# A change to a kernel

A Trainium2 kernel in Tile for eight cores. Each change is traced through the code before it is run; then its result is given, and at the end why.

## The inputs

From the reference program:

~~~python
kernel_name = 'mk_macaron_d1_jaxref_r4_376ae8'
~~~

The reference program's inputs, by name, type and shape, before any split over the cores:

~~~text
L0_attn_x: bfloat16 [4, 2048, 256]
L0_attn_Wk: bfloat16 [256, 256]
L0_attn_Wv: bfloat16 [256, 256]
L0_attn_Wr: bfloat16 [256, 256]
L0_attn_Wo: bfloat16 [256, 256]
L0_attn_time_decay: bfloat16 [256]
L0_attn_time_first: bfloat16 [256]
L0_attn_mixer_scale: bfloat16 [256]
L0_attn_Wfc: bfloat16 [1024, 256]
L0_attn_Wmlp: bfloat16 [256, 1024]
L0_attn_mlp_scale: bfloat16 [256]
L0_ffn_Wq: bfloat16 [256, 256]
L0_ffn_bq: bfloat16 [256]
L0_ffn_Wk: bfloat16 [256, 256]
L0_ffn_bk: bfloat16 [256]
L0_ffn_Wv: bfloat16 [256, 256]
L0_ffn_bv: bfloat16 [256]
L0_ffn_Wp: bfloat16 [256, 256]
L0_ffn_bp: bfloat16 [256]
L0_ffn_Wr: bfloat16 [15, 256]
L0_ffn_br: bfloat16 [15]
L0_ffn_Ws: bfloat16 [2, 256]
L0_ffn_bs: bfloat16 [2]
L0_ffn_temperature: bfloat16 [16, 1, 1]
L0_ffn_query_embedding: bfloat16 [16, 1, 16]
~~~

## The kernel

This version passes the check below. Parts that the changes do not touch are left out, as marked.

~~~python
import contextlib
import numpy as np
import concourse.bass as bass
from concourse import mybir
F32 = mybir.dt.float32
BF = mybir.dt.bfloat16
AF = mybir.ActivationFunctionType
OP = mybir.AluOpType
AX = mybir.AxisListType
ET = mybir.EngineType
GRP = [list(range(8))]
EPS = 1e-5
RMS_EPS = 1e-6
NB = 4
W = 256
LAT = 180.0
class Chain:
    def __init__(self, prio, gen=None):
        self.prio, self.gen, self.t, self.last, self.req = prio, gen, 0.0, "DVE", ("dve", 0)
class Sched:
    def __init__(self):
        self.clk = {"PE": 0.0, "ACT": 0.0, "DVE": 0.0}
        self.misc_q, self.lock, self.cur, self.gens = [0.0], None, Chain(0), []
        self.cols = 0.0
    def add(self, e, cost):
        c = self.cur
        start = max(self.clk[e], c.t + (LAT if c.last != e else (0.0 if e == "PE" else 50.0)))
        self.clk[e] = c.t = start + cost
        c.last = e
    def spawn(self, prio, gen, t=None):
        c = Chain(prio, gen)
        c.t = self.cur.t if t is None else t
        self.gens.append(c)
        self.gens.sort(key=lambda g: g.prio)
    def hold(self):
        self.lock = self.cur
    def free(self):
        self.misc_q, self.lock = [self.cur.t], None
# ... lines 39 to 52 left out
        old, self.cur = self.cur, c
# ... lines 54 to 63 left out
        self.cur = old
    def can(self, c, limit):
        t = self.start(c)
        if t is None:
            return False
        k = c.req[0]
        if k == "until":
            return True
        if k == "pe":
            return t + c.req[1] <= limit
        if k == "act":
            return t <= self.clk["ACT"] + 100
        return t <= max(self.clk["DVE"], self.clk["ACT"] - 700) + 100
    def fill(self, limit):
        go = True
        while go:
            go = False
            for c in list(self.gens):
                if self.can(c, limit):
                    self.step(c)
                    go = True
                    break
    def force(self):
        best = None
        for c in self.gens:
            t = self.start(c)
            if t is not None:
                t += 300.0 * min(c.prio, 10)
                if best is None or t < best[0]:
                    best = (t, c)
        assert best is not None, [(c.prio, c.req) for c in self.gens]
        self.step(best[1])
class Eng:
    def __init__(self, eng, name, st):
        self._e, self._n, self._st = eng, name, st
# ... lines 99 to 125 left out
def input_shard_spec():
    return {"L0_attn_x": (("core_a", "core_b"), None, None)}
def kernel(tc, ins, outs):
    nc = tc.nc
    out = outs[0]
    st = Sched()
    V, S, G, T = Eng(nc.vector, "DVE", st), Eng(nc.scalar, "ACT", st), nc.gpsimd, Eng(nc.tensor, "PE", st)
# ... lines 133 to 142 left out
    with es:
# ... lines 144 to 146 left out
        wk = es.enter_context(tc.sbuf_pool(name="wk", bufs=1))
        sm = es.enter_context(tc.sbuf_pool(name="sm", bufs=3))
        ptp = es.enter_context(tc.sbuf_pool(name="ptp", bufs=5))
        xch = es.enter_context(tc.sbuf_pool(name="xch", bufs=1))
        ps = es.enter_context(tc.psum_pool(name="ps", bufs=2))
        pacc = es.enter_context(tc.psum_pool(name="pacc", bufs=1))
        pm = es.enter_context(tc.psum_pool(name="pm", bufs=1))
        def misc(shape, dt=F32):
            return pm.tile(shape, dt, name="misc", tag="misc")
        identb = cst.tile([128, 128], BF, name="identb")
        nc.gpsimd.dma_start(out=identb[:], in_=ident_d[:, :])
        x_sb = [act.tile([128, 4, 256], BF, name=f"x_{b}") for b in range(NB)]
        def load_x(b, s):
            start = b * 512 + (par * 256 if s == 0 else (256 - par * 256))
            nc.sync.dma_start(
                out=x_sb[b][:, 2 * s:2 * s + 2, :],
                in_=x_in[0, bass.ds(start, 256), :].rearrange("(t p) d -> p t d", p=128),
            )
        def load_w(key, rows, cols, eng):
            p = min(128, rows)
            t = nat.tile([p, (rows + 127) // 128, cols], BF, name=f"n_{key}")
            eng.dma_start(out=t[:], in_=ins[key][:, :].rearrange("(c p) d -> p c d", p=p))
            return t
        def bcast(key, n, ap=None):
            t = cst.tile([128, n], BF, name=f"b_{key}")
            src = ap if ap is not None else ins[key][:]
            nc.gpsimd.dma_start(out=t[:], in_=src.partition_broadcast(128))
            return t
# ... lines 175 to 186 left out
        zT1 = [act.tile([128, 2, 512], BF, name=f"zT1_{b}") for b in range(NB)]
        qpad = act.tile([128, 2, 4, 4, 32], BF, name="qpad")
        V.memset(qpad[:], 0.0)
        wqT = cst.tile([128, 2, 256], BF, name="wqT")
        wvT = cst.tile([128, 2, 256], BF, name="wvT")
        wkT = cst.tile([128, 2, 256], BF, name="wkT")
        wp_n = load_w("L0_ffn_Wp", 256, 256, nc.sync)
        g_n = nat.tile([17, 1, 256], BF, name="g_n")
# ... lines 195 to 204 left out
        def new_kv(nm):
            o = KV()
            o.nm = nm
            o.kT = [[act.tile([128, 512], BF, name=f"kT{nm}_{g}_{b}") for b in range(NB)] for g in range(2)]
            o.v = [act.tile([128, 4, 16, 17], BF, name=f"v{nm}_{b}") for b in range(NB)]
            for b in range(NB):
                G.memset(o.v[b][:, :, :, 16:17], 1.0)
            o.qT = [None] * NB
            o.mT = [None] * NB
            return o
        kv1 = new_kv("a")
        kv2 = new_kv("b")
        bg_ = cst.tile([128, 17], BF, name="bg")
# ... lines 218 to 220 left out
        bph = cst.tile([128, 256], F32, name="bph")
        G.tensor_scalar(bph[:], bp_b[:], 0.5, 0.0, OP.mult, OP.add)
        def chan(key, nm):
            t = cst.tile([128, 2], BF, name=nm + "_h")
            nc.gpsimd.dma_start(out=t[:], in_=ins[key][:].rearrange("(c p) -> p c", p=128))
            return t
# ... lines 227 to 230 left out
        parf = cst.tile([128, 1], F32, name="parf")
        nc.sync.dma_start(out=parf[:], in_=par_d[bass.ds(pid, 1), :].rearrange("o p -> p o"))
        iot = cst.tile([128, W], F32, name="iot")
        iot_d = nc.inline_tensor(np.arange(W, dtype=np.float32)[None, :], name="iota_c")
        nc.gpsimd.dma_start(out=iot[:], in_=iot_d[0, :].partition_broadcast(128))
        part = [act.tile([128, 2, 2, 8, 17], F32, name=f"part{b}") for b in range(NB)]
        okt = cst.tile([128, 2, 8], F32, name="okt")
        G.memset(okt[:], 1.0)
        etd = cst.tile([128, 2], F32, name="etd")
        ew = cst.tile([128, 2], F32, name="ew")
        dec = cst.tile([128, 2], F32, name="dec")
        eu = cst.tile([128, 2], F32, name="eu")
        ewp = cst.tile([128, 2, W], F32, name="ewp")
        sp = cst.tile([128, 16], F32, name="sp")
        qesp = cst.tile([128, 2, 16, 16], F32, name="qesp")
        es.enter_context(tc.manual_schedule(engines={ET.PE, ET.Activation, ET.DVE}))
        done = set()
        A, D = ("act", 0), ("dve", 0)
        def P(c=430, dep=None):
            c = c * 0.62
            return ("pe", c) if dep is None else ("pe", c, dep)
        def now():
            return st.cur.t
        def until(*keys):
            return ("until", lambda: all(k in done for k in keys))
        def acquire(k):
            return ("until", lambda: k not in held)
        held = set()
        one1 = cst.tile([1, 128], BF, name="one1")
        V.memset(one1[:], 1.0)
        mhalf = cst.tile([128, 4], F32, name="mhalf")
        G.memset(mhalf[:], -0.5)
        ones = cst.tile([128, 128], BF, name="ones")
        G.memset(ones[:], 1.0)
        onec = cst.tile([128, 1], BF, name="onec")
        G.memset(onec[:], 1.0)
        def rsqrt_act(dst):
            S.activation(dst, dst, AF.Ln)
            S.activation(dst, dst, AF.Exp, scale=-0.5)
        def rsqrt_pool(dst, add):
            n = 1
            for d in dst.shape[1:]:
                n *= d
            if add:
                G.tensor_scalar(dst, dst, add, None, OP.add)
            nh = mhalf[:, 0:n] if len(dst.shape) == 2 else mhalf[:, 0:n].rearrange("p (a b) -> p a b", b=dst.shape[2])
            G.tensor_tensor(dst, dst, nh, OP.pow)
            st.cur.t, st.cur.last = st.cur.t + LAT + 165 * n + 100, "POOL"
        def stats(xt, ts, nm="b"):
            bs = sm.tile([128, 4, 6], F32, name="bst", tag="bst")
            mv = sm.tile([128, 4, 2], F32, name="bmv", tag="bmv" + nm)
            for t in ts:
                V.bn_stats(bs[:, t, :], xt[:, t, :])
            for t in ts:
                V.bn_aggr(mv[:, t, :], bs[:, t, :])
            return mv
        def apply_ln(xt, dst, mv, rs, ts):
            for t in ts:
                V.tensor_scalar(dst[:, t, :], xt[:, t, :], mv[:, t, 0:1], rs[:, t:t + 1], OP.subtract, OP.mult)
        def two(first, second, dep=None):
            yield P(430, dep)
            st.hold()
            first()
            yield P(430)
            second()
        def transp(src, dst, ts):
            n = len(ts)
            pt = misc([128, 2, n, 128], BF)
            for c in range(2):
                for i, t in enumerate(ts):
                    T.transpose(pt[:, c, i, :], src[:, t, c * 128:(c + 1) * 128], identb[:])
            V.tensor_copy(dst, pt[:].rearrange("p c t q -> p c (t q)"))
            st.free()
        def transp4(src, dst):
            pt = misc([128, 2, 4, 128], BF)
            for c in range(2):
                for t in range(4):
                    T.transpose(pt[:, c, t, :], src[:, t, c * 128:(c + 1) * 128], identb[:])
                if c == 0:
                    st.hold()
                    yield P()
            V.tensor_copy(dst, pt[:].rearrange("p c t q -> p c (t q)"))
            st.free()
        def k_mm(p, g, zT, c, lo, hi):
            T.matmul(p[:, lo:hi], lhsT=wkT[:, c, 128 * g:128 * g + 128], rhs=zT[:, c, lo:hi], start=(c == 0), stop=(c == 1))
        def k_proj(kv, b, g, zT, dep):
            yield P(430, dep)
            st.hold()
            p = misc([128, 512])
            k_mm(p, g, zT, 0, 0, 512)
            yield P()
            k_mm(p, g, zT, 1, 0, 512)
            V.tensor_copy(kv.kT[g][b][:], p[:])
            st.free()
            done.add((kv.nm, "k", b, g, 0))
            done.add((kv.nm, "k", b, g, 1))
        def v_proj(kv, b, t2, zT, dep=None):
# ... lines 328 to 344 left out
        def kv_steps(kv, b, zT, dep):
            yield from k_proj(kv, b, 0, zT, dep)
            yield from v_proj(kv, b, 0, zT, dep)
            yield from v_proj(kv, b, 1, zT, dep)
            yield from k_proj(kv, b, 1, zT, dep)
        def q_transp(dst, src):
            p = misc([128, 4, W], BF)
            for g in range(4):
                for t in range(2):
                    T.transpose(p[:, g, t * 128:(t + 1) * 128], src[:, t, g].rearrange("p j d -> p (j d)"), identb[:])
                if g == 1:
                    st.hold()
                    yield P()
            V.tensor_copy(dst, p[:])
            st.free()
        def put_q(qf):
            for e in range(2):
                V.tensor_tensor(
                    qpad[:].rearrange("p t (g e) j d -> p (t g) e j d", e=2)[:, :, e, :, 16 * e:16 * e + 16],
                    qf[:].rearrange("p t (g j e d) -> p (t g) j e d", j=4, e=2, d=16)[:, :, :, e, :],
                    qesp[:].rearrange("p t (g j e) d -> p (t g) j e d", j=4, e=2)[:, :, :, e, :], OP.add,
                )
        def q_steps(kv, b, zT, safe=False):
# ... lines 368 to 371 left out
            qf = wk.tile([128, 2, 256], F32, name="qf", tag="qf")
# ... lines 373 to 380 left out
            sq = wk.tile([128, 2, 256], F32, name="sq", tag="sq")
            V.tensor_tensor(sq[:], qf[:], qf[:], OP.mult)
            ss = sm.tile([128, 32], F32, name="ss", tag="ss")
# ... lines 384 to 397 left out
            kv.qT[b] = act.tile([128, 4, W], BF, name=f"qT{kv.nm}_{b}", tag=f"qT{b}")
            yield from q_transp(kv.qT[b][:], qpad)
            if safe:
                yield until(*[(kv.nm, "k", bb, g, s) for bb in range(NB) for g in range(2) for s in range(2)])
                mx = sm.tile([128, 2, 16, NB], F32, name="mx", tag="mx", bufs=1)
                for h in range(16):
                    g, j, e = h // 8, h % 8 // 2, h % 2
                    for t in range(2):
                        for bb in range(NB):
                            yield P()
                            p = misc([128, 512])
                            T.matmul(
                                p[:], lhsT=kv.qT[b][32 * j:32 * j + 32, 2 * g + e, t * 128:(t + 1) * 128],
                                rhs=kv.kT[g][bb][32 * j:32 * j + 32, :], start=True, stop=True,
                            )
                            V.tensor_reduce(mx[:, t, h, bb:bb + 1], p[:], axis=AX.X, op=OP.max)
                            st.free()
                yield D
                mr = sm.tile([128, 2, 16], F32, name="mr", tag="mr", bufs=1)
                V.tensor_reduce(mr[:], mx[:], axis=AX.X, op=OP.max)
                mpad = wk.tile([128, 2, 4, 4, 32], BF, name="mpad", tag="sq")
                V.memset(mpad[:], 0.0)
# ... lines 420 to 426 left out
                kv.mT[b] = wk.tile([128, 4, W], BF, name=f"mT{b}", tag=("x10", "x11", "y0", "y1")[b])
                yield from q_transp(kv.mT[b][:], mpad)
            held.discard("q")
            done.add((kv.nm, "q", b))
        def wtrans(nat_t, dst, o0, ic, n, p=128):
            pt = misc([128, n, p], BF)
            for o in range(n):
                T.transpose(pt[:, o, :], nat_t[:, o0 + o, ic * 128:(ic + 1) * 128], identb[0:p, 0:p])
            V.tensor_copy(dst, pt[:])
            st.free()
        def wtrans256(nat_t, dst4):
            pt = misc([128, 2, 2, 128], BF)
            for ic in range(2):
                for o in range(2):
                    T.transpose(pt[:, ic, o, :], nat_t[:, o, ic * 128:(ic + 1) * 128], identb[:])
            V.tensor_copy(dst4, pt[:])
            st.free()
        def o4(t):
            return t[:].rearrange("p c (o q) -> p c o q", o=2)
        part_used = {}
        def normalize(hdst, G2, src):
            rc = sm.tile([128, 2, 8], F32, name="rc", tag="rc")
            V.reciprocal(rc[:], src[:, :, :, 16])
            V.tensor_tensor(okt[:], okt[:], src[:, :, :, 16], OP.max)
            for q in range(2):
                V.tensor_tensor(
                    hdst[:, q, G2 * 128:(G2 + 1) * 128].rearrange("p (j d) -> p j d", d=16), src[:, q, :, 0:16],
                    rc[:, q, :].unsqueeze(2).to_broadcast([128, 8, 16]), OP.mult,
                )
            V.tensor_tensor(okt[:], okt[:], rc[:], OP.max)
        hts = {}
        def job(kv, qb, blocks):
            lastj = blocks[-1] == NB - 1
            def on_group(G2, acc):
                k = (kv.nm, qb, G2)
                pa = part[qb][:, G2]
                if k in part_used:
                    V.tensor_tensor(pa, acc, pa, OP.add)
                else:
                    V.tensor_copy(pa, acc)
                part_used[k] = 1
                acc_t[0] = st.cur.t
                if lastj:
                    st.spawn(-1, finish(G2))
            def finish(G2):
                yield D
                if (kv.nm, qb) not in hts:
                    hts[kv.nm, qb] = act.tile([128, 2, 256], BF, name=f"h{kv.nm}{qb}", tag=f"h{qb}")
                normalize(hts[kv.nm, qb], G2, part[qb][:, G2])
                done.add(("h" + kv.nm, qb, G2))
            keys = [(b, t) for b in blocks for t in range(4)]
            for G2 in range(2):
                for kt, (b, t) in enumerate(keys):
                    for j in range(4):
                        yield (kv, qb, G2, b, t, j, kt == 0 and j == 0, kt == len(keys) - 1 and j == 3, on_group)
        att = Chain(0)
        def ensure(keys):
            for r in keys:
                guard = 0
                while r not in done:
                    st.force()
                    guard += 1
                    assert guard < 20000, r
        def emit_qk(ch, shift):
            for (kv, qb, G2, b, t, j, first, last, fn) in ch:
                ensure([(kv.nm, "q", qb), (kv.nm, "k", b, G2, t // 2)])
            att.t, att.last = max(att.t, st.clk["PE"]), "PE"
            sc = ps.tile([128, 3, 512], F32, name="sc", tag="sc")
            for i, (kv, qb, G2, b, t, j, first, last, fn) in enumerate(ch):
                nc.tensor.matmul(
                    sc[:, i, :], lhsT=kv.kT[G2][b][32 * j:32 * j + 32, t * 128:(t + 1) * 128],
                    rhs=kv.qT[qb][32 * j:32 * j + 32, 2 * G2:2 * G2 + 2, :].rearrange("p e q -> p (e q)"),
                    start=True, stop=not shift,
                )
                if shift:
                    nc.tensor.matmul(
                        sc[:, i, :], lhsT=ones[32 * j:32 * j + 1, :],
                        rhs=kv.mT[qb][32 * j:32 * j + 1, 2 * G2:2 * G2 + 2, :].rearrange("p e q -> p (e q)"),
                        start=False, stop=True,
                    )
            st.clk["PE"] = max(st.clk["PE"], st.clk["ACT"] + LAT) + 390
            return sc, st.clk["PE"]
        cur = [None]
        acc_t = [0.0]
        live = [False]
        def new_acc():
            cur[0] = pacc.tile([128, 512], F32, name="acc", tag="acc")
        def keep_warm(n, start=False):
            for i in range(n):
                nc.tensor.matmul(cur[0][:, 272:512], lhsT=identb[:], rhs=wqT[:].rearrange("p c d -> p (c d)")[:, 0:240], start=start and i == 0, stop=False, skip_group_check=True)
                st.clk["PE"] += 126
                st.cols += 240
        def emit_av(items):
            for i, pt, (kv, qb, G2, b, t, j, first, last, fn) in items:
                ensure([(kv.nm, "v", b, t // 2)])
                if first:
                    st.clk["PE"] = max(st.clk["PE"], acc_t[0] + LAT)
                    new_acc()
                acc = cur[0][:, 0:272].rearrange("p (q h d) -> p q h d", q=2, h=8)
                live[0] = not last
                for gg in range(2):
                    h = 2 * j + gg
                    for q in range(2):
                        nc.tensor.matmul(
                            acc[:, q, h, :], lhsT=pt[:, i, gg * W + q * 128:gg * W + (q + 1) * 128],
                            rhs=kv.v[b][:, t, 8 * G2 + h, :],
                            start=(first and gg == 0 and q == 0), stop=(last and gg == 1 and q == 1),
                            skip_group_check=True,
                        )
                st.clk["PE"] += 120
                if last:
                    old, st.cur = st.cur, att
                    att.t, att.last = st.clk["PE"], "PE"
                    fn(G2, acc)
                    st.cur = old
        def run_stream(items, shift=False):
            chs = [items[i:i + 3] for i in range(0, len(items), 3)]
            scs = {0: emit_qk(chs[0], shift)}
            if len(chs) > 1:
                scs[1] = emit_qk(chs[1], shift)
            todo = []
            if not shift:
                new_acc()
                keep_warm(8, True)
                live[0] = True
            due = 0.0
            for c in range(len(chs)):
                n = len(chs[c])
                pt = ptp.tile([128, 3, 512], BF, name="pt", tag="pt")
                sc, ready = scs.pop(c)
                nc.scalar.activation(pt[:, 0:n, :], sc[:, 0:n, :], AF.Exp)
                st.clk["ACT"] = max(st.clk["ACT"], ready + LAT) + 51 + 427 * n
                if c + 2 < len(chs):
                    scs[c + 2] = emit_qk(chs[c + 2], shift)
                todo += [(i, pt, it) for i, it in enumerate(chs[c])]
                cut = len(todo)
                for k in range(1, len(todo)):
                    if todo[k][2][6] and c + 1 < len(chs):
                        cut = k
                        break
                if todo[0][2][6] and len(todo) <= 6 and c + 1 < len(chs) and acc_t[0] + LAT > st.clk["PE"] + 50:
                    cut = 0
                emit_av(todo[:cut])
                todo = todo[cut:]
                st.cols = 0.0
                limit = st.clk["ACT"] + 1331 + SLACK
                st.fill(limit)
                due = min(2400.0, due + WARM + (1200 if c % 6 == 5 else 0) - st.cols)
                if ("kv2", NB - 1) not in done and not shift and live[0] and due > 0:
                    n = min(int(due / 240 + 0.5), int((limit - st.clk["PE"]) / 126) + (2 if due > 1300 else 0))
                    keep_warm(max(0, n))
                    due -= 240 * max(0, n)
                due = max(due, 0.0)
        SLACK = 450
        WARM = 760
        sp_t = sm.tile([128, 16], F32, name="tabs", bufs=1)
        bst = sm.tile([128, 4, 6], F32, name="bst_r", bufs=1)
        mv0 = sm.tile([128, 4, 2], F32, name="bmv_r", bufs=1)
        rs0 = sm.tile([128, 4], F32, name="lrs_r", bufs=1)
        z0 = wk.tile([128, 4, 256], BF, name="z", tag="z")
        xa = x_sb[0]
        ra = ps.tile([128, 3, 1024], BF, name="sc", tag="sc")
        def wbank(k, nat_t):
            v = ra[:, k, 0:512].rearrange("p (c o q) -> p c o q", c=2, o=2)
            for ic in range(2):
                for o in range(2):
                    T.transpose(v[:, ic, o, :], nat_t[:, o, ic * 128:(ic + 1) * 128], identb[:])
            return v
        def bn(ts):
            for t in ts:
                V.bn_stats(bst[:, t, :], xa[:, t, :])
            for t in ts:
                V.bn_aggr(mv0[:, t, :], bst[:, t, :])
            V.tensor_scalar(rs0[:, ts[0]:ts[0] + 2], mv0[:, ts[0]:ts[0] + 2, 1], EPS, None, OP.add)
# ... lines 601 to 617 left out
        qb0 = pacc.tile([128, 2, 256], F32, name="acc", tag="acc")
# ... lines 619 to 622 left out
        sq = wk.tile([128, 2, 256], F32, name="sq", tag="sq")
# ... lines 624 to 632 left out
        ss = sm.tile([128, 32], F32, name="ss", tag="ss")
# ... lines 634 to 643 left out
        qf = wk.tile([128, 2, 256], F32, name="qf", tag="qf")
# ... lines 645 to 648 left out
        def kbank(g):
            p = ps.tile([128, 3, 512], F32, name="sc", tag="sc")[:, 0, :]
            for c in range(2):
                k_mm(p, g, zT1[0], c, 0, 512)
            S.activation(kv1.kT[g][0][:], p, AF.Copy)
            done.add(("a", "k", 0, g, 0))
            done.add(("a", "k", 0, g, 1))
# ... lines 656 to 659 left out
        kv1.qT[0] = act.tile([128, 4, W], BF, name="qTa_0", tag="qT0")
        def qt_half(hf, bank, evac):
            for i in range(2):
                for t in range(2):
                    T.transpose(bank[:, i, t * 128:(t + 1) * 128], qpad[:, t, 2 * hf + i].rearrange("p j d -> p (j d)"), identb[:])
            evac(kv1.qT[0][:, 2 * hf:2 * hf + 2, :], bank[:])
        qt_half(0, pacc.tile([128, 2, W], BF, name="acc", tag="acc"), V.tensor_copy)
# ... lines 667 to 673 left out
        def ln_all():
            for b in range(1, NB):
# ... lines 676 to 678 left out
                rs = sm.tile([128, 4], F32, name="lrs", tag="lrsk")
# ... lines 680 to 682 left out
                z = wk.tile([128, 4, 256], BF, name="z", tag="z")
# ... lines 684 to 688 left out
        def kv1_block(b):
            yield until(("zT1", b), "blk0")
            yield from kv_steps(kv1, b, zT1[b], zt1_t[b])
        wpT = cst.tile([128, 2, 256], BF, name="wpT")
        wgT = cst.tile([128, 2, 17], BF, name="wgT")
        w2k = cst.tile([128, 2, 256], BF, name="w2k")
        w2v = cst.tile([128, 2, 256], BF, name="w2v")
        w2r = cst.tile([128, 2, 256], BF, name="w2r")
        w2o = cst.tile([128, 2, 256], BF, name="w2o")
        wfc = cst.tile([128, 2, 1024], BF, name="wfc")
        wml = cst.tile([128, 8, 256], BF, name="wml")
        ms = cst.tile([128, 2], F32, name="ms")
        mls = cst.tile([128, 2], F32, name="mls")
        netd = cst.tile([128, 2], F32, name="netd")
        def q1_block(b):
            yield until(("zT1", b))
            st.cur.t = zt1_t[b]
            yield from q_steps(kv1, b, zT1[b])
        def weights():
            yield until(*[("a", "k", b, 1, 1) for b in range(NB)])
            yield P(430)
            wtrans256(wp_n, o4(wpT))
            for ic in range(2):
                yield P(100)
                wtrans(g_n, wgT[:, ic, :].unsqueeze(1), 0, ic, 1, 17)
            yield A
            S.activation(etd[:], td_h[:], AF.Exp)
            S.activation(eu[:], tf_h[:], AF.Exp)
            yield D
            V.tensor_scalar(netd[:], etd[:], -1.0, None, OP.mult)
            V.tensor_copy(ms[:], ms_h[:])
            V.tensor_copy(mls[:], mls_h[:])
            for o in range(2):
                V.tensor_scalar(w2o_n[:, o, :], w2o_n[:, o, :], ms[:, o:o + 1], None, OP.mult)
            yield A
            S.activation(ew[:], etd[:], AF.Exp, scale=-1.0)
            S.activation(dec[:], etd[:], AF.Exp, scale=-float(W))
            for c in range(2):
                S.activation(ewp[:, c, :], iot[:], AF.Exp, scale=netd[:, c:c + 1])
            w_t = now()
            for n_, d in ((w2k_n, w2k), (w2v_n, w2v), (w2r_n, w2r), (w2o_n, w2o)):
                yield P(430, w_t)
                wtrans256(n_, o4(d))
            for ic in range(2):
                for hf in range(2):
                    yield P(430, w_t)
                    wtrans(wfc_n, wfc[:, ic, 512 * hf:512 * hf + 512].rearrange("p (o q) -> p o q", o=4), 4 * hf, ic, 4)
            yield D
            for o in range(2):
                V.tensor_scalar(wml_n[:, o, :], wml_n[:, o, :], mls[:, o:o + 1], None, OP.mult)
            for o in range(2):
                for hf in range(2):
                    yield P()
                    pt = misc([128, 4, 128], BF)
                    for i in range(4):
                        ic = 4 * hf + i
                        T.transpose(pt[:, i, :], wml_n[:, o, ic * 128:(ic + 1) * 128], identb[:])
                    V.tensor_copy(wml[:, 4 * hf:4 * hf + 4, o * 128:(o + 1) * 128], pt[:])
                    st.free()
            done.add("w")
        def ffn_post(hb, res, dst, nm):
            yield P(430)
            hT = wk.tile([128, 2, W], BF, name="hT", tag="hT" + nm)
            transp(hb, hT[:], range(2))
            yield P(60)
            gp = misc([128, 2, 17])
            for q in range(2):
                for c in range(2):
                    T.matmul(gp[:, q, :], lhsT=hT[:, c, q * 128:(q + 1) * 128], rhs=wgT[:, c, :], start=(c == 0), stop=(c == 1))
            lg = sm.tile([128, 2, 20], F32, name="lg", tag="lg" + nm, bufs=1)
            V.tensor_tensor(lg[:, :, 0:17], gp[:], bg_[:].unsqueeze(1).to_broadcast([128, 2, 17]), OP.add)
            st.free()
            top = sm.tile([128, 2, 8], F32, name="top", tag="top")
            for q in range(2):
                V.max(top[:, q, :], lg[:, q, 0:15])
            smx = sm.tile([128, 2, 1], F32, name="smx", tag="smx")
            V.tensor_tensor(smx[:], lg[:, :, 15:16], lg[:, :, 16:17], OP.max)
            V.tensor_tensor(lg[:, :, 17:20], top[:, :, 0:3], top[:, :, 0:1].to_broadcast([128, 2, 3]), OP.subtract)
            V.tensor_tensor(lg[:, :, 15:17], lg[:, :, 15:17], smx[:].to_broadcast([128, 2, 2]), OP.subtract)
            V.tensor_tensor(lg[:, :, 0:15], lg[:, :, 0:15], top[:, :, 0:1].to_broadcast([128, 2, 15]), OP.subtract)
            yield A
            S.activation(lg[:], lg[:], AF.Exp)
            yield D
            sums = sm.tile([128, 3, 2], F32, name="sums", tag="sums")
            V.tensor_reduce(sums[:, 0, :], lg[:, :, 0:15], axis=AX.X, op=OP.add)
            V.tensor_reduce(sums[:, 1, :], lg[:, :, 15:17], axis=AX.X, op=OP.add)
            V.tensor_reduce(sums[:, 2, :], lg[:, :, 17:20], axis=AX.X, op=OP.add)
            rc = sm.tile([128, 2, 2], F32, name="grc", tag="grc")
            V.reciprocal(rc[:], sums[:, 0:2, :])
            gt = sm.tile([128, 2], F32, name="gt", tag="gt")
            V.tensor_tensor(gt[:], sums[:, 2, :], rc[:, 0, :], OP.mult)
            V.scalar_tensor_tensor(gt[:], gt[:], 3.0, lg[:, :, 16], OP.mult, OP.mult)
            V.tensor_tensor(gt[:], gt[:], lg[:, :, 15], OP.add)
            V.tensor_tensor(gt[:], gt[:], rc[:, 1, :], OP.mult)
            yield P()
            st.hold()
            p = misc([128, 2, 256])
            for q in range(2):
                if q:
                    yield P()
                for c in range(2):
                    T.matmul(p[:, q, :], lhsT=hT[:, c, q * 128:(q + 1) * 128], rhs=wpT[:, c, :], start=(c == 0), stop=(c == 1))
            for q in range(2):
                V.scalar_tensor_tensor(dst[:, q, :], p[:, q, :], gt[:, q:q + 1], res[:, q, :], OP.mult, OP.add)
            st.free()
        def allgather(mine, every, pat, stream):
            with tc.collective(replica_groups=GRP, shared_outs=[every[:]], sems=1, stream=stream) as cc:
                (recv,) = cc.sems
                cc.remote_dma_broadcast_einops(every[:], mine, remote_sem=recv, repeat=pat)
                cc.wait_inc(recv, 16, acquire=[every[:]])
        chain = {"C": None}
        x2rs = {}
        def mid(b, safe=False):
            nb = str(b % 2)
            yield until(("ha", b, 0), ("ha", b, 1), "w")
            yield until(*([("mid", b - 2)] if b >= 2 else []))
            xr = wk.tile([128, 2, 256], F32, name="xr", tag="y" + nb)
            G.tensor_tensor(xr[:], x_sb[b][:, 0:2, :], bph[:].unsqueeze(1).to_broadcast([128, 2, 256]), OP.add)
            x1 = wk.tile([128, 2, 256], F32, name="x1", tag="x1" + nb)
            yield from ffn_post(hts["a", b], xr, x1, nb)
            mv = stats(x1, range(2), nb)
            rr = sm.tile([128, 2, 2], F32, name="rr", tag="rr")
# ... lines 811 to 814 left out
            nrm = wk.tile([128, 2, 256], BF, name="nrm", tag="nrm" + nb)
            y = wk.tile([128, 2, 256], F32, name="y", tag="y" + nb)
            for t in range(2):
                V.tensor_scalar(nrm[:, t, :], x1[:, t, :], mv[:, t, 0:1], rr[:, 1, t:t + 1], OP.subtract, OP.mult)
            yield P(430)
            nT = wk.tile([128, 2, W], BF, name="nT", tag="nT" + nb)
            transp(nrm, nT[:], range(2))
            n_t = now()
            def proj(w, dep):
                yield P(430, dep)
                st.hold()
                p = misc([128, 2, W])
                for c in range(2):
                    if c:
                        yield P()
                    for ic in range(2):
                        T.matmul(p[:, c, :], lhsT=w[:, ic, c * 128:(c + 1) * 128], rhs=nT[:, ic, :], start=(ic == 0), stop=(ic == 1))
                return p
            kS = wk.tile([128, 2, W], F32, name="kS", tag="kS" + nb)
            p = yield from proj(w2k, n_t)
            V.tensor_copy(kS[:], p[:])
            st.free()
            kvv = wk.tile([128, 2, W], F32, name="kvv", tag="kvv" + nb)
# ... lines 838 to 840 left out
            stt = wk.tile([128, 2, W + 1], F32, name="stt", tag="stt" + nb)
            E = sm.tile([128, 2], F32, name="E", tag="E")
# ... lines 843 to 846 left out
            Eg = xch.tile([128, 8, 2], F32, name=f"Eg{b}", tag=f"Eg{b}")
# ... lines 848 to 853 left out
            sg = wk.tile([128, 2, W], F32, name="sg", tag="kS" + nb)
# ... lines 855 to 865 left out
            Ep = sm.tile([128, 2], F32, name="Ep", tag="Ep")
            V.tensor_copy(Ep[:], Eg[:, bass.ds(peer, 1), :].rearrange("p o f -> p (o f)"))
            df = sm.tile([128, 2], F32, name="df", tag="df")
            V.tensor_tensor(df[:], Ep[:], E[:], OP.subtract)
            Ee = sm.tile([128, 2], F32, name="Ee", tag="Ee")
            V.scalar_tensor_tensor(Ee[:], df[:], parf[:, 0:1], E[:], OP.mult, OP.add)
            mids = sm.tile([128, 2], F32, name="mids", tag="mids")
            init = sm.tile([128, 2], F32, name="init", tag="init")
            C = chain["C"]
# ... lines 875 to 882 left out
            rw = wk.tile([128, 2, W], BF, name="rw", tag="rw" + nb)
# ... lines 884 to 886 left out
            nC = cst.tile([128, 2], F32, name=f"C{b}", tag=f"C{b}")
            Eo = sm.tile([128, 2], F32, name="Eo", tag="Eo")
# ... lines 889 to 904 left out
            r2 = sm.tile([128, 2], F32, name="r2", tag="r2")
# ... lines 906 to 909 left out
            n2 = wk.tile([128, 2, 256], BF, name="n2", tag="nrm" + nb)
# ... lines 911 to 913 left out
            n2T = wk.tile([128, 2, W], BF, name="n2T", tag="nT" + nb)
# ... lines 915 to 919 left out
            h2 = wk.tile([128, 8, W], BF, name="h2", tag="h2")
            for m2 in range(4):
# ... lines 922 to 930 left out
                hu = wk.tile([128, 2, W], BF, name="hu", tag="hu", bufs=2)
                V.tensor_copy(hu[:], p[:])
                st.free()
                hl = wk.tile([128, 2, W], BF, name="hl", tag="hl")
                V.scalar_tensor_tensor(hl[:], hu[:], 0.5, hu[:], OP.mult, OP.max)
                V.tensor_tensor(h2[:, 2 * m2:2 * m2 + 2, :], hl[:], hl[:], OP.mult)
            x2 = wk.tile([128, 2, 256], F32, name="x2", tag="kvv" + nb)
            h_t = now()
            for q in range(2):
                for hh in range(4):
                    yield P()
                    if q == 0 and hh == 0:
                        st.hold()
                        p = misc([128, 2, 256])
                    for m in range(2 * hh, 2 * hh + 2):
                        T.matmul(p[:, q, :], lhsT=h2[:, m, q * 128:(q + 1) * 128], rhs=wml[:, m, :], start=(m == 0), stop=(m == 7))
# ... lines 947 to 950 left out
            rs = sm.tile([128, 4], F32, name="lrs", tag="lrs")
            V.tensor_scalar(rs[:, 0:2], mv[:, 0:2, 1], EPS, None, OP.add)
            if b % 2 == 0:
                x2rs[b // 2] = nat.tile([128, 4, 256], F32, name=f"x2r{b}", tag=("n_L0_attn_Wfc", "n_L0_attn_Wmlp")[b // 2])
            x2r = x2rs[b // 2][:, 2 * (b % 2):2 * (b % 2) + 2, :]
            G.tensor_tensor(x2r, x2[:], bph[:].unsqueeze(1).to_broadcast([128, 2, 256]), OP.add)
            rsqrt_pool(rs[:, 0:2], 0.0)
            yield D
            z2 = wk.tile([128, 2, 256], BF, name="z2", tag="nrm" + nb)
            apply_ln(x2, z2, mv, rs, (0, 1))
            yield until(*([("kv2", b - 2)] if b >= 2 else []))
            yield P(430)
            zT = act.tile([128, 2, 512], BF, name=f"zT2_{b}", tag="zT2", bufs=2)
            transp(z2, zT[:, :, 0:W], range(2))
            zm = wk.tile([128, 2 * W], BF, name="zm", tag="zm" + nb)
            V.tensor_copy(zm[:].rearrange("p (c n) -> p c n", c=2), zT[:, :, 0:W])
            zg = xch.tile([128, 8, 2 * W], BF, name=f"zg{b}", tag="g", bufs=2)
            allgather(zm[:], zg, "R p f -> S p R f", "z")
            done.add(("mid", b))
            st.spawn((25, 35, 39, 49)[b], kv2_block(b, zT, zg, st.cur.t + 7000, safe))
        def kv2_block(b, zT, zg, tz, safe):
            if not safe:
                yield from q_steps(kv2, b, zT)
            st.cur.t = max(st.cur.t, tz)
            yield D
            V.tensor_copy(zT[:, :, W:2 * W], zg[:, bass.ds(peer, 1), :].rearrange("p o (c n) -> p (o c) n", c=2))
            yield from kv_steps(kv2, b, zT, now())
            done.add(("kv2", b))
            if safe:
                V.tensor_copy(zT1[b][:, :, 0:W], zT[:, :, 0:W])
        def post(b, final=False):
            yield until(("hb", b, 0), ("hb", b, 1))
            o = wk.tile([128, 514], BF, name="o", tag="o")
            x2r = x2rs[b // 2][:, 2 * (b % 2):2 * (b % 2) + 2, :]
            yield from ffn_post(hts["b", b], x2r, o[:, 0:512].rearrange("p (t d) -> p t d", t=2), "0")
            if final:
                okm = sm.tile([128, 1], F32, name="okm", bufs=1)
                V.tensor_reduce(okm[:], okt[:].rearrange("p a b -> p (a b)"), axis=AX.X, op=OP.max)
                V.tensor_scalar(o[:, 512:513], okm[:], 1e30, None, OP.is_le)
                V.memset(o[:, 513:514], 0.0)
            n = 514 if final else 512
            og = xch.tile([128, 8, n], BF, name=f"og{b}", tag="g", bufs=2)
            allgather(o[:, 0:n], og, "R p f -> S p R f", "o")
            for r in range(8):
                row = b * 512 + (r % 2) * 256
                nc.sync.dma_start(
                    out=out[r // 2, row:row + 256, :].rearrange("(t p) d -> p t d", p=128),
                    in_=og[:, r, 0:512].rearrange("p (t d) -> p t d", t=2),
                )
            if final:
                fin["og"] = og
        fin = {}
        def drain():
            while st.gens:
                st.force()
        st.spawn(1, ln_all())
        for b in range(1, NB):
            st.spawn(1 + b, kv1_block(b))
            st.spawn((0, 6, 15, 18)[b], q1_block(b))
        st.spawn(7, weights())
        for b in range(NB):
            st.spawn(10 + 10 * b, mid(b))
            st.spawn(60, post(b, b == NB - 1))
        items = []
        for bl in ([0], [1], [2], [3]):
            items += job(kv1, 0, bl)
        for qb in range(1, NB):
            items += job(kv1, qb, range(NB))
        for qb, bl in ((0, [0]), (1, [0]), (0, [1]), (1, [1]), (2, [0, 1]), (0, [2]), (1, [2]), (2, [2]), (3, [0, 1, 2]), (0, [3]), (1, [3]), (2, [3]), (3, [3])):
            items += job(kv2, qb, bl)
        run_stream(items)
        drain()
        og = fin["og"]
        okr = sm.tile([128, 1], F32, name="okr", bufs=1)
        V.tensor_reduce(okr[:], og[:, :, 512], axis=AX.X, op=OP.min)
        okb = sm.tile([128, 1], BF, name="okb", bufs=1)
        V.tensor_copy(okb[:], okr[:])
        pk = misc([1, 1])
        T.matmul(pk[:], lhsT=okb[:], rhs=onec[:], start=True, stop=True)
        bad = sm.tile([1, 1], mybir.dt.int32, name="bad", bufs=1)
        V.tensor_scalar(bad[:], pk[:], 127.5, None, OP.is_lt)
        st.free()
        rv = nc.values_load(bad[0:1, 0:1], min_val=0, max_val=1)
        with tc.If(rv != 0, preferred_fallthrough_block=False):
            keep = {k for k in done if k in ("w",) or k[0] in ("a", "zT1") and k[1] != "q"}
            done.clear()
            done.update(keep)
            part_used.clear()
            hts.clear()
            x2rs.clear()
            for b in range(NB):
                st.spawn(0, q_steps(kv1, b, zT1[b], True))
                drain()
            items = []
            for b in range(NB):
                items += job(kv1, b, range(NB))
            run_stream(items, True)
            for b in range(NB):
                st.spawn(0, mid(b, True))
                drain()
            for b in range(NB):
                st.spawn(0, q_steps(kv2, b, zT1[b], True))
                drain()
            items = []
            for b in range(NB):
                items += job(kv2, b, range(NB))
            run_stream(items, True)
            for b in range(NB):
                st.spawn(0, post(b))
                drain()
~~~

## The check

Each version is built for the chip and then run in the instruction-level simulator with its race detector on. The run must end, and the outputs must be finite and agree with the reference within bounds. A version can fail by a data race, a semaphore race, a deadlock, NaN or inf, wrong values, a read of memory that it has not written, or a refusal by the build. The simulator fills memory that was never written with NaN and refuses most reads of bytes that still belong to an earlier tile. Tile gives a tile its slot at its first write; tiles of one tag take their slots in the order in which the code first writes them, while other ready work may be reordered; a deadlock over slots is found when the kernel is built.

## Change 1, to the kernel above

~~~diff
--- before.py
+++ after.py
@@ -444,17 +444,34 @@
         def o4(t):
             return t[:].rearrange("p c (o q) -> p c o q", o=2)
         part_used = {}
-        def normalize(hdst, G2, src):
+        def normalize(hdst, G2, src, qs=(0, 1)):
+            a, z = qs[0], qs[-1] + 1
             rc = sm.tile([128, 2, 8], F32, name="rc", tag="rc")
-            V.reciprocal(rc[:], src[:, :, :, 16])
-            V.tensor_tensor(okt[:], okt[:], src[:, :, :, 16], OP.max)
-            for q in range(2):
+            V.reciprocal(rc[:, a:z], src[:, a:z, :, 16])
+            V.tensor_tensor(okt[:, a:z], okt[:, a:z], src[:, a:z, :, 16], OP.max)
+            for q in qs:
                 V.tensor_tensor(
                     hdst[:, q, G2 * 128:(G2 + 1) * 128].rearrange("p (j d) -> p j d", d=16), src[:, q, :, 0:16],
                     rc[:, q, :].unsqueeze(2).to_broadcast([128, 8, 16]), OP.mult,
                 )
-            V.tensor_tensor(okt[:], okt[:], rc[:], OP.max)
+            V.tensor_tensor(okt[:, a:z], okt[:, a:z], rc[:, a:z], OP.max)
         hts = {}
+        def half_job(kv, qb, b, hf):
+            def on_group(G2, acc):
+                pa = part[qb][:, G2, hf]
+                V.tensor_tensor(pa, acc[:, hf], pa, OP.add)
+                acc_t[0] = st.cur.t
+                st.spawn(-1, fin_half(G2))
+            def fin_half(G2):
+                yield D
+                if (kv.nm, qb) not in hts:
+                    hts[kv.nm, qb] = act.tile([128, 2, 256], BF, name=f"h{kv.nm}{qb}", tag=f"h{qb}")
+                normalize(hts[kv.nm, qb], G2, part[qb][:, G2], (hf,))
+                done.add(("h" + kv.nm, qb, G2, hf))
+            for G2 in range(2):
+                for t in range(4):
+                    for jp in range(2):
+                        yield (kv, qb, G2, b, t, (jp, hf), t == 0 and jp == 0, t == 3 and jp == 1, on_group)
         def job(kv, qb, blocks):
             lastj = blocks[-1] == NB - 1
             def on_group(G2, acc):
@@ -493,6 +510,15 @@
             att.t, att.last = max(att.t, st.clk["PE"]), "PE"
             sc = ps.tile([128, 3, 512], F32, name="sc", tag="sc")
             for i, (kv, qb, G2, b, t, j, first, last, fn) in enumerate(ch):
+                if isinstance(j, tuple):
+                    for s in range(2):
+                        o = 64 * j[0] + 32 * s
+                        nc.tensor.matmul(
+                            sc[:, i, 256 * s:256 * s + 256], lhsT=kv.kT[G2][b][o:o + 32, t * 128:(t + 1) * 128],
+                            rhs=kv.qT[qb][o:o + 32, 2 * G2:2 * G2 + 2, 128 * j[1]:128 * j[1] + 128],
+                            start=True, stop=True,
+                        )
+                    continue
                 nc.tensor.matmul(
                     sc[:, i, :], lhsT=kv.kT[G2][b][32 * j:32 * j + 32, t * 128:(t + 1) * 128],
                     rhs=kv.qT[qb][32 * j:32 * j + 32, 2 * G2:2 * G2 + 2, :].rearrange("p e q -> p (e q)"),
@@ -524,15 +550,15 @@
                     new_acc()
                 acc = cur[0][:, 0:272].rearrange("p (q h d) -> p q h d", q=2, h=8)
                 live[0] = not last
-                for gg in range(2):
-                    h = 2 * j + gg
-                    for q in range(2):
-                        nc.tensor.matmul(
-                            acc[:, q, h, :], lhsT=pt[:, i, gg * W + q * 128:gg * W + (q + 1) * 128],
-                            rhs=kv.v[b][:, t, 8 * G2 + h, :],
-                            start=(first and gg == 0 and q == 0), stop=(last and gg == 1 and q == 1),
-                            skip_group_check=True,
-                        )
+                if isinstance(j, tuple):
+                    dst = [(j[1], 4 * j[0] + u) for u in range(4)]
+                else:
+                    dst = [(u % 2, 2 * j + u // 2) for u in range(4)]
+                for u, (q, h) in enumerate(dst):
+                    nc.tensor.matmul(
+                        acc[:, q, h, :], lhsT=pt[:, i, 128 * u:128 * u + 128], rhs=kv.v[b][:, t, 8 * G2 + h, :],
+                        start=(first and u == 0), stop=(last and u == 3), skip_group_check=True,
+                    )
                 st.clk["PE"] += 120
                 if last:
                     old, st.cur = st.cur, att
@@ -746,49 +772,52 @@
                     V.tensor_copy(wml[:, 4 * hf:4 * hf + 4, o * 128:(o + 1) * 128], pt[:])
                     st.free()
             done.add("w")
-        def ffn_post(hb, res, dst, nm):
+        def ffn_post(hb, res, dst, nm, ts=(0, 1)):
+            n = len(ts)
             yield P(430)
             hT = wk.tile([128, 2, W], BF, name="hT", tag="hT" + nm)
-            transp(hb, hT[:], range(2))
+            transp(hb, hT[:, :, 0:128 * n], ts)
             yield P(60)
-            gp = misc([128, 2, 17])
-            for q in range(2):
+            gp = misc([128, n, 17])
+            for q in range(n):
                 for c in range(2):
                     T.matmul(gp[:, q, :], lhsT=hT[:, c, q * 128:(q + 1) * 128], rhs=wgT[:, c, :], start=(c == 0), stop=(c == 1))
-            lg = sm.tile([128, 2, 20], F32, name="lg", tag="lg" + nm, bufs=1)
-            V.tensor_tensor(lg[:, :, 0:17], gp[:], bg_[:].unsqueeze(1).to_broadcast([128, 2, 17]), OP.add)
+            lgt = sm.tile([128, 2, 20], F32, name="lg", tag="lg" + nm, bufs=1)
+            lg = lgt[:, 0:n, :]
+            V.tensor_tensor(lg[:, :, 0:17], gp[:], bg_[:].unsqueeze(1).to_broadcast([128, n, 17]), OP.add)
             st.free()
             top = sm.tile([128, 2, 8], F32, name="top", tag="top")
-            for q in range(2):
+            for q in range(n):
                 V.max(top[:, q, :], lg[:, q, 0:15])
             smx = sm.tile([128, 2, 1], F32, name="smx", tag="smx")
-            V.tensor_tensor(smx[:], lg[:, :, 15:16], lg[:, :, 16:17], OP.max)
-            V.tensor_tensor(lg[:, :, 17:20], top[:, :, 0:3], top[:, :, 0:1].to_broadcast([128, 2, 3]), OP.subtract)
-            V.tensor_tensor(lg[:, :, 15:17], lg[:, :, 15:17], smx[:].to_broadcast([128, 2, 2]), OP.subtract)
-            V.tensor_tensor(lg[:, :, 0:15], lg[:, :, 0:15], top[:, :, 0:1].to_broadcast([128, 2, 15]), OP.subtract)
+            V.tensor_tensor(smx[:, 0:n], lg[:, :, 15:16], lg[:, :, 16:17], OP.max)
+            V.tensor_tensor(lg[:, :, 17:20], top[:, 0:n, 0:3], top[:, 0:n, 0:1].to_broadcast([128, n, 3]), OP.subtract)
+            V.tensor_tensor(lg[:, :, 15:17], lg[:, :, 15:17], smx[:, 0:n].to_broadcast([128, n, 2]), OP.subtract)
+            V.tensor_tensor(lg[:, :, 0:15], lg[:, :, 0:15], top[:, 0:n, 0:1].to_broadcast([128, n, 15]), OP.subtract)
             yield A
-            S.activation(lg[:], lg[:], AF.Exp)
+            S.activation(lg, lg, AF.Exp)
             yield D
             sums = sm.tile([128, 3, 2], F32, name="sums", tag="sums")
-            V.tensor_reduce(sums[:, 0, :], lg[:, :, 0:15], axis=AX.X, op=OP.add)
-            V.tensor_reduce(sums[:, 1, :], lg[:, :, 15:17], axis=AX.X, op=OP.add)
-            V.tensor_reduce(sums[:, 2, :], lg[:, :, 17:20], axis=AX.X, op=OP.add)
+            V.tensor_reduce(sums[:, 0, 0:n], lg[:, :, 0:15], axis=AX.X, op=OP.add)
+            V.tensor_reduce(sums[:, 1, 0:n], lg[:, :, 15:17], axis=AX.X, op=OP.add)
+            V.tensor_reduce(sums[:, 2, 0:n], lg[:, :, 17:20], axis=AX.X, op=OP.add)
             rc = sm.tile([128, 2, 2], F32, name="grc", tag="grc")
-            V.reciprocal(rc[:], sums[:, 0:2, :])
-            gt = sm.tile([128, 2], F32, name="gt", tag="gt")
-            V.tensor_tensor(gt[:], sums[:, 2, :], rc[:, 0, :], OP.mult)
-            V.scalar_tensor_tensor(gt[:], gt[:], 3.0, lg[:, :, 16], OP.mult, OP.mult)
-            V.tensor_tensor(gt[:], gt[:], lg[:, :, 15], OP.add)
-            V.tensor_tensor(gt[:], gt[:], rc[:, 1, :], OP.mult)
+            V.reciprocal(rc[:, :, 0:n], sums[:, 0:2, 0:n])
+            gtt = sm.tile([128, 2], F32, name="gt", tag="gt")
+            gt = gtt[:, 0:n]
+            V.tensor_tensor(gt, sums[:, 2, 0:n], rc[:, 0, 0:n], OP.mult)
+            V.scalar_tensor_tensor(gt, gt, 3.0, lg[:, :, 16], OP.mult, OP.mult)
+            V.tensor_tensor(gt, gt, lg[:, :, 15], OP.add)
+            V.tensor_tensor(gt, gt, rc[:, 1, 0:n], OP.mult)
             yield P()
             st.hold()
-            p = misc([128, 2, 256])
-            for q in range(2):
+            p = misc([128, n, 256])
+            for q in range(n):
                 if q:
                     yield P()
                 for c in range(2):
                     T.matmul(p[:, q, :], lhsT=hT[:, c, q * 128:(q + 1) * 128], rhs=wpT[:, c, :], start=(c == 0), stop=(c == 1))
-            for q in range(2):
+            for q in range(n):
                 V.scalar_tensor_tensor(dst[:, q, :], p[:, q, :], gt[:, q:q + 1], res[:, q, :], OP.mult, OP.add)
             st.free()
         def allgather(mine, every, pat, stream):
@@ -978,26 +1007,36 @@
             done.add(("kv2", b))
             if safe:
                 V.tensor_copy(zT1[b][:, :, 0:W], zT[:, :, 0:W])
-        def post(b, final=False):
+        def post(b):
             yield until(("hb", b, 0), ("hb", b, 1))
-            o = wk.tile([128, 514], BF, name="o", tag="o")
+            o = wk.tile([128, 512], BF, name="o", tag="o")
             x2r = x2rs[b // 2][:, 2 * (b % 2):2 * (b % 2) + 2, :]
-            yield from ffn_post(hts["b", b], x2r, o[:, 0:512].rearrange("p (t d) -> p t d", t=2), "0")
-            if final:
-                okm = sm.tile([128, 1], F32, name="okm", bufs=1)
-                V.tensor_reduce(okm[:], okt[:].rearrange("p a b -> p (a b)"), axis=AX.X, op=OP.max)
-                V.tensor_scalar(o[:, 512:513], okm[:], 1e30, None, OP.is_le)
-                V.memset(o[:, 513:514], 0.0)
-            n = 514 if final else 512
-            og = xch.tile([128, 8, n], BF, name=f"og{b}", tag="g", bufs=2)
-            allgather(o[:, 0:n], og, "R p f -> S p R f", "o")
+            yield from ffn_post(hts["b", b], x2r, o[:].rearrange("p (t d) -> p t d", t=2), "0")
+            og = xch.tile([128, 8, 512], BF, name=f"og{b}", tag="g", bufs=2)
+            allgather(o[:], og, "R p f -> S p R f", "o")
             for r in range(8):
                 row = b * 512 + (r % 2) * 256
                 nc.sync.dma_start(
                     out=out[r // 2, row:row + 256, :].rearrange("(t p) d -> p t d", p=128),
-                    in_=og[:, r, 0:512].rearrange("p (t d) -> p t d", t=2),
+                    in_=og[:, r, :].rearrange("p (t d) -> p t d", t=2),
                 )
-            if final:
+        def post_half(b, hf):
+            yield until(("hb", b, 0, hf), ("hb", b, 1, hf))
+            n = 258 if hf else 256
+            o = wk.tile([128, n], BF, name="o", tag="o" if hf else "oh")
+            x2r = x2rs[b // 2][:, 2 * (b % 2) + hf:2 * (b % 2) + hf + 1, :]
+            yield from ffn_post(hts["b", b], x2r, o[:, 0:256].unsqueeze(1), "0", (hf,))
+            if hf:
+                okm = sm.tile([128, 1], F32, name="okm", bufs=1)
+                V.tensor_reduce(okm[:], okt[:].rearrange("p a b -> p (a b)"), axis=AX.X, op=OP.max)
+                V.tensor_scalar(o[:, 256:257], okm[:], 1e30, None, OP.is_le)
+                V.memset(o[:, 257:258], 0.0)
+            og = xch.tile([128, 8, n], BF, name=f"og{b}{hf}", tag="g", bufs=2)
+            allgather(o[:], og, "R p f -> S p R f", "o")
+            for r in range(8):
+                row = b * 512 + (r % 2) * 256 + hf * 128
+                nc.sync.dma_start(out=out[r // 2, row:row + 128, :], in_=og[:, r, 0:256])
+            if hf:
                 fin["og"] = og
         fin = {}
         def drain():
@@ -1010,19 +1049,24 @@
         st.spawn(7, weights())
         for b in range(NB):
             st.spawn(10 + 10 * b, mid(b))
-            st.spawn(60, post(b, b == NB - 1))
+            if b < NB - 1:
+                st.spawn(60, post(b))
+        for hf in range(2):
+            st.spawn(61, post_half(NB - 1, hf))
         items = []
         for bl in ([0], [1], [2], [3]):
             items += job(kv1, 0, bl)
         for qb in range(1, NB):
             items += job(kv1, qb, range(NB))
-        for qb, bl in ((0, [0]), (1, [0]), (0, [1]), (1, [1]), (2, [0, 1]), (0, [2]), (1, [2]), (2, [2]), (3, [0, 1, 2]), (0, [3]), (1, [3]), (2, [3]), (3, [3])):
+        for qb, bl in ((0, [0]), (1, [0]), (0, [1]), (1, [1]), (2, [0, 1]), (0, [2]), (1, [2]), (2, [2]), (3, [0, 1, 2]), (0, [3]), (1, [3]), (2, [3])):
             items += job(kv2, qb, bl)
+        for hf in range(2):
+            items += half_job(kv2, NB - 1, NB - 1, hf)
         run_stream(items)
         drain()
         og = fin["og"]
         okr = sm.tile([128, 1], F32, name="okr", bufs=1)
-        V.tensor_reduce(okr[:], og[:, :, 512], axis=AX.X, op=OP.min)
+        V.tensor_reduce(okr[:], og[:, :, 256], axis=AX.X, op=OP.min)
         okb = sm.tile([128, 1], BF, name="okb", bufs=1)
         V.tensor_copy(okb[:], okr[:])
         pk = misc([1, 1])
~~~

### Trace

1. Hunks in order.
- `normalize` takes `qs` and slices `rc`, `okt` and `src` by `a:z`.
- New `half_job`: reads `acc[:, hf]`, adds into `part[qb][:, G2, hf]`, and yields items whose `j` is a tuple `(jp, hf)`.
- `emit_qk` gains a tuple branch: two matmuls into columns 0:256 and 256:512 of `sc[:, i]`.
- `emit_av` maps `u` 0..3 to `(q, h)` through `dst`.
- `ffn_post` takes `ts`; its shapes use `n`.
- `post` loses `final`; new `post_half` uses tags "o", "oh" and "g", and the flag column moves to 256.
- The spawns and the job list change; `okr` reads column 256.

2. `normalize`. With the default `qs`, `a, z = 0, 2`, as before. With `(1,)`, `a, z = 1, 2`: `rc[:, 1:2]` is written by the reciprocal, and the loop reads only `rc[:, 1, :]`. No unwritten half is read, so this closes.

3. `half_job` bookkeeping. Does `part[3]` hold data before the unconditional add? Job `(3, [0, 1, 2])` comes earlier in the list and, through `V.tensor_copy(pa, acc)`, `kv2`'s first group overwrites both halves. Its `lastj` is false, since `blocks[-1]` is 2, so `finish` is not spawned early. The add runs on DVE after that copy, and the Tile dependency on `part3` orders the two. Closed.

Items: per `hf`, 2 G2 x 4 t x 2 jp = 16, so 32 in all. The removed job had 2 x 4 x 4 = 32. Each group has 8 items: first at t=0, jp=0, last at t=3, jp=1.

4. Head mapping. For jp=1, s=1: `o = 64 + 32 = 96`, which is j=3. `rhs` gives e=0 and e=1 with 128 queries each, landing at columns 256..383 and 384..511. In `emit_av`, u=2 gives h = 4+2 = 6 and u=3 gives h = 7, and `2*j+e` gives 6 and 7. For jp=0, s=0, u=0 gives h=0. The numbers agree.

For an integer j, u=1 gives `(1, 2j)` from `pt` column 128, and the old code had gg=0, q=1 at column 128. The order is equal. Only the first item's u=0 matmul has `start`, so it clears the bank once and the other columns overwrite. On the tuple path only `acc[:, hf]` is written, and only that is read. Closed.

5. The new matmuls in `emit_qk`. Operand legality: `lhsT` is [32, 128]; `rhs` is [32, 2, 128] with a row step of 256; the output is [128, 256] fp32. The counts agree at 256 columns. Partitions start at 0/32/64/96, all legal tile positions. Whether the builder demands equal dimension lists is not printed; nothing shown refuses it.

Banks: `sc` is [128, 3, 512] F32, so `sc[:, i, :]` is 2048 bytes per partition, exactly one bank. In the old loop one item meant one j, so one row tile owned bank i. The shift matmul uses `ones[32 * j:32 * j + 1, :]`, the same row group again. Items with different j went to different i, hence different banks.

In the new loop jp=0 issues `o = 0` (row group 0) into columns 0:256 of bank i, then `o = 32` (row group 1) into columns 256:512 of the same bank i. For jp=1 the groups are 2 and 3. All 128 output partitions are written, so all four quadrants are shared.

6. Does anything order those two writes? They follow each other on the TensorE queue with no other instruction between them. The Trainium skill's TensorE page states that K=32 matmuls in different row groups run concurrently, with starts about 4 ns apart. MATMULs start and end in program order, but that does not make the first end before the second starts: 256 columns stream for over 100 ns. The two therefore overlap.

The Trainium skill's PSUM page says different row tiles cannot access one PSUM bank at the same time, that software must synchronise them, and that on one bank and quadrant this raised `PSUM_COLLISION` or gave wrong sums. Disjoint columns do not help, because the conflict is by bank and quadrant.

Could Tile insert a wait? Two TensorE instructions in one tile get queue order only, and two row tiles in one bank are precisely the exception to its bank safety. No semaphore and no `tc` dependency stands in the loop. The `start=True` on the second clears bits only, so values alone would survive if the two were serial. The suspicion holds: a PSUM bank conflict, met at the first half item and repeated in all 32.

7. Did the older code have the same pattern elsewhere? The safe path gives each row tile its own `misc` tile and reads it on DVE before the next. `emit_av` uses K=128, so there is a single row tile. The conflict is new.

8. `ffn_post` with `ts=(1,)`. `transp` builds [128, 2, 1, 128], and `hT[:, :, 0:128]` matches "p c (t q)". The reads `hT[:, c, 0:128]` were written. `lg` is filled in columns 0:17, then 17:20, before Exp over `lg`. `sums[:, k, 0:1]` is written before `rc[:, :, 0:1]`. `res` has one row of `x2r` at `2 * (b % 2) + hf`, and `dst` is [128, 1, 256]. Closed.

9. `post_half`. For hf=1, `o` has 258 columns: 0:256 from `ffn_post`, 256 from `is_le`, 257 from the memset, so the whole broadcast source is written. For hf=0 it is 256. Tag "g" holds at most 8 x 512 x 2 = 8192 bytes, below the former 8 x 514 x 2 = 8224. Tag "oh" adds 512 bytes, partly offset by the smaller "o".

Output rows: `row + hf * 128` matches "(t p)" with t = hf. `fin["og"]` is set by hf=1, and column 256 is the flag.

10. Waits. `("hb", 3, G2, hf)` is added by `fin_half` and waited on under the same tuple. In the fallback branch `done` is cleared and `post(3)` waits on the three-part key that `finish` adds through `job`. `h` tag "h3" is requested once per pass through `hts`. No cycle appears.

11. Weighing. The index maps, shapes and keys hold. The fault is the pair of adjacent row-tile matmuls in one PSUM bank. It is on the main path on every schedule, since the pair is adjacent in program order on TensorE. The remaining doubts are whether the builder objects to the three-dimensional `rhs` first, and whether the detector sees TensorE against itself. The forecast is a PSUM bank conflict, reported as a race.

Verdict before the run: it fails with a data race (chance of passing: 17 in 100).

### Result

The version deadlocked.

~~~text
concourse.bass_interp.DeadlockException: Deadlock detected!
Tile misc_9029 (needed by I-9030, InstMatmult from kernel.py::124) is waiting for a slot of tag 'misc' (without tag= or offset=, a tile's tag is its name) of pool 'pm' (bufs=1); all of that tag's slots are held by misc_9025.
Tile hT_9024 (needed by I-9028, InstTensorCopy from kernel.py::124) is waiting for a slot of tag 'hT0' of pool 'wk' (bufs=1); all of that tag's slots are held by hT_8923.
If the tiles on a line above must be live at the same time, raise bufs= for their tag or give some of them another tag.
Core 0, ins I-9031, InstMatmult from kernel.py::124 deadlocked waiting for instruction I-9030, InstMatmult from kernel.py::124 to start in instruction I-9031
Core 0, ins I-9032, InstTensorScalarPtr from kernel.py::124 deadlocked waiting for instruction I-9031, InstMatmult from kernel.py::124 to complete in instruction I-9032
Core 0, ins I-9036, InstRemoteDMABroadcastHostgenTriggerAnt from kernel.py::826 deadlocked waiting for instruction I-9032, InstTensorScalarPtr from kernel.py::124 to complete in instruction I-9036
Core 0, ins I-9037, InstRemoteWaitInc from kernel.py::827 deadlocked waiting for instruction I-9036, InstRemoteDMABroadcastHostgenTriggerAnt from kernel.py::826 to complete in instruction I-9037
Core 0, ins I-9038, InstDMACopy from kernel.py::1038 deadlocked waiting for instruction I-9037, InstRemoteWaitInc from kernel.py::827 to complete in instruction I-9038
Core 0, ins I-9039, InstDMACopy from kernel.py::1038 deadlocked waiting for instruction I-9037, InstRemoteWaitInc from kernel.py::827 to complete in instruction I-9039
Core 0, ins I-9042, InstDMACopy from /op
~~~

## Trying a fix

The message shows two one-slot tags waiting on each other. Line 1038 lies in `post_half`, and the matmuls I-9030 and I-9031 with the single I-9032 before the broadcast fit its `p` product with `n` = 1, evidently for `hf` 0. They need `misc_9029`, but `misc_9025` holds `misc` until I-9028 copies it into `hT_9024`. That copy, the other half's `transp`, needs `hT0`, held by `hT_8923`, which I-9031 still has to read. The change set this off by spawning two `post_half` chains that both pass `"0"` to `ffn_post`; chains interleave at yields, and `hold` guards only `misc`. `lg0`, also `bufs=1`, has the same slip. One repair is to give overlapping halves separate `hT` and `lg` slots. Suffix `"1"` is free once `mid(3)` ends, so passing it for `hf` 0 covers both tags without new storage.

~~~diff
--- before.py
+++ after.py
@@ -1026,5 +1026,5 @@
             o = wk.tile([128, n], BF, name="o", tag="o" if hf else "oh")
             x2r = x2rs[b // 2][:, 2 * (b % 2) + hf:2 * (b % 2) + hf + 1, :]
-            yield from ffn_post(hts["b", b], x2r, o[:, 0:256].unsqueeze(1), "0", (hf,))
+            yield from ffn_post(hts["b", b], x2r, o[:, 0:256].unsqueeze(1), str(1 - hf), (hf,))
             if hf:
                 okm = sm.tile([128, 1], F32, name="okm", bufs=1)
~~~

The halves now hold `hT1`/`lg1` and `hT0`/`lg0`, so neither `transp` copy waits for the other's product. `mid(3)`, the last other user of suffix `"1"`, precedes block 3 of `kv2`. The other small tags have three slots, and the space total is unchanged. `post(2)` and `hf` 1 still share `"0"`, but a whole half job separates their starts. The main doubt is whether the row-tile pair of trace steps 5 and 6 is reported next. Chance of passing: 77 in 100.

The patched version failed with a data race.

~~~text
concourse.bass_interp.WorkerRaceCondition: Worker process crashed during simulation: 1 (exit code 1), 2 (exit code 1), 3 (exit code 1), 4 (exit code 1), 5 (exit code 1), 6 (exit code 1), 7 (exit code 1), 8 (exit code 1)
Worker 1 raised bass_rust.PsumBankConflict: PSUM bank conflict (core 0): PE WRITE(sc_8638) and the earlier PE WRITE(sc_8638) both use PSUM bank 5, partitions 0-31, and nothing orders them: the earlier instruction is PE instruction #12194 and engine PE is only synchronized with PE instructions through #12118. PSUM collision: two Tensor Engine matmuls from different row tiles (stationary operands at SBUF partitions 0 and 32, tiling mode 32x128) write the same PSUM bank quadrant (partitions 0-127 and 0-127) without ordering. The PE array runs different row tiles of one tiling mode concurrently; o [cut]
[cut]
~~~

### A second try, on top of the first

The deadlock no longer shows; the fault it hid now does, the one steps 5 and 6 of the trace found. The message names two PE writes to one `sc` tile in bank 5, stationary operands at partitions 0 and 32, tiling mode 32x128; the rest is cut. They fit the `jp` = 0 pair in `emit_qk`: `o = 64 * j[0] + 32 * s` gives 0, then 32, while both outputs lie in `sc[:, i]`, one 2 KiB bank. `jp` = 1 gives 64 and 96. That `o` line set it off. One repair is to fill each bank from one row tile. Pairing two key tiles of one `j`, instead of two `j` of one key tile, keeps 256 columns per matmul, 8 items per group and one bank per item. `half_job` and `emit_av` must follow the new layout.

~~~diff
--- before.py
+++ after.py
@@ -470,7 +470,7 @@
                 done.add(("h" + kv.nm, qb, G2, hf))
             for G2 in range(2):
-                for t in range(4):
-                    for jp in range(2):
-                        yield (kv, qb, G2, b, t, (jp, hf), t == 0 and jp == 0, t == 3 and jp == 1, on_group)
+                for t in (0, 2):
+                    for j in range(4):
+                        yield (kv, qb, G2, b, t, (j, hf), t == 0 and j == 0, t == 2 and j == 3, on_group)
         def job(kv, qb, blocks):
             lastj = blocks[-1] == NB - 1
@@ -513,7 +513,7 @@
                 if isinstance(j, tuple):
                     for s in range(2):
-                        o = 64 * j[0] + 32 * s
+                        o = 32 * j[0]
                         nc.tensor.matmul(
-                            sc[:, i, 256 * s:256 * s + 256], lhsT=kv.kT[G2][b][o:o + 32, t * 128:(t + 1) * 128],
+                            sc[:, i, 256 * s:256 * s + 256], lhsT=kv.kT[G2][b][o:o + 32, (t + s) * 128:(t + s + 1) * 128],
                             rhs=kv.qT[qb][o:o + 32, 2 * G2:2 * G2 + 2, 128 * j[1]:128 * j[1] + 128],
                             start=True, stop=True,
@@ -552,10 +552,10 @@
                 live[0] = not last
                 if isinstance(j, tuple):
-                    dst = [(j[1], 4 * j[0] + u) for u in range(4)]
+                    dst = [(j[1], 2 * j[0] + u % 2, t + u // 2) for u in range(4)]
                 else:
-                    dst = [(u % 2, 2 * j + u // 2) for u in range(4)]
-                for u, (q, h) in enumerate(dst):
+                    dst = [(u % 2, 2 * j + u // 2, t) for u in range(4)]
+                for u, (q, h, tt) in enumerate(dst):
                     nc.tensor.matmul(
-                        acc[:, q, h, :], lhsT=pt[:, i, 128 * u:128 * u + 128], rhs=kv.v[b][:, t, 8 * G2 + h, :],
+                        acc[:, q, h, :], lhsT=pt[:, i, 128 * u:128 * u + 128], rhs=kv.v[b][:, tt, 8 * G2 + h, :],
                         start=(first and u == 0), stop=(last and u == 3), skip_group_check=True,
                     )
~~~

Both matmuls of a half item now use row group `j[0]`, so no bank receives two row tiles. Column block `u` holds key tile `t + u // 2` and head `2 * j[0] + u % 2`, which `emit_av` matches; each head still meets four key tiles. With `t` 0 or 2, `t // 2` still names the right keys for `ensure`. The counts, spaces and start flag are unchanged. The remaining risk is a fault later in the tail, such as `post(2)` against `hf` 1. Chance of passing: 86 in 100.

The patched version passed the check.

The run confirms the two patches together on the printed check; the patched version was not run on a chip. They cure both faults and write no explicit wait. Given up is the pairing of two row tiles in one item. "A whole half job" undercounts: two half jobs lie between the last inputs of `post(2)` and of `hf` 1. Those two still share `hT0` and `lg0`, kept apart by timing alone; an `until` would order them.

## Why change 1 failed

The deciding rule, from the code and the first message: `misc` and `hT0` have one slot each, and first writes of a tag follow code order. Before the change `post(2)` and `post(3)` also shared "0", kept apart by timing, with the whole `(3, [3])` job between their last inputs. The second rule is the Trainium skill's PSUM page: software must order different row tiles on one bank. One `j` per item had kept that.

On a chip. The build stops while the instructions are being ordered, so no program exists and nothing reaches a chip.

The trace in hindsight. Step 10 is wrong: "No cycle appears" rested on the `done` keys and on one tag, "h3", and never on the slots of `hT0` and `misc`. Its count for "h3" is also off, harmlessly: `ha3` and `hb3` both take that tag in one pass. Step 8 followed a single call of `ffn_post` with `ts=(1,)` and closed it; the step 9 tag check covered "g" and "oh" but not `"hT" + nm`. Following one call suffices only if one post ends before the next starts, but both halves are spawned at 61 and `force` picks by time.

Steps 5 and 6 hold: once the deadlock was gone, the detector reported the two row tiles in one PSUM bank, which also settles step 11's doubt whether it sees TensorE against itself. Step 11 ranked that fault first although a slot deadlock stops the build earlier. The patched version gives each half item one row group and passes.

To carry over. When a change splits one generator into two that may interleave, list every tag with fewer slots than the chains that may hold it at once, and check whether one chain can hold a slot while it waits for another slot whose release needs the first. When a change packs matmuls from different row tiles into one PSUM tile, check that no two of them write one bank and quadrant without something that orders them.
